# A change to a kernel

A Trainium2 kernel in Tile for eight cores. Each change is traced through the code before it is run; then its result is given, and at the end why.

## The reference

~~~python
import numpy as np
import jax
import jax.numpy as jnp
def _softmax(x, axis=-1):
    return jax.nn.softmax(x, axis=axis)
def _gelu(x):
    return jax.nn.gelu(x, approximate=True)
def _silu(x):
    return jax.nn.silu(x)
def _sigmoid(x):
    return jax.nn.sigmoid(x)
def _layernorm(x, axis=-1, eps=1e-05):
    m = jnp.mean(x, axis=axis, keepdims=True)
    v = jnp.var(x, axis=axis, keepdims=True)
    return (x - m) / jnp.sqrt(v + eps)
def _scatter_add(tgt, idx, src, axis=0):
    return tgt.at[idx].add(src)
def _segment_sum(src, seg, n):
    return jax.ops.segment_sum(src, seg, n)
kernel_name = 'mk_prb_d1_jaxref_r8_6bd542'
def setup_float32(seed: int=0):
    np.random.seed(seed)
    _w = jnp.asarray
    def _L0_attn_setup():
        import jax, jax.numpy as jnp
        import numpy as np
        import math
        EMBED_DIM = 128
        NDIM = 2
        SCALE = math.sqrt(1.0 / NDIM)
        def _ema_kernel(delta, alpha, beta, gamma, length):
            p = jax.nn.sigmoid(delta)
            a = jax.nn.sigmoid(alpha)
            q = 1.0 - p * a
            t = jnp.arange(length, dtype=q.dtype)
            vander = t[None, None, :] * jnp.log(q)
            kernel = p * beta * jnp.exp(vander)
            return jnp.einsum('dnl,dn->dl', kernel, gamma * SCALE)
        key = jax.random.key(0)
        ks = jax.random.split(key, 6)
        B, S, D, N = (4, 1024, EMBED_DIM, NDIM)
        x = jax.random.normal(ks[0], (B, S, D), dtype=jnp.float32)
        delta = 0.2 * jax.random.normal(ks[1], (D, N, 1), dtype=jnp.float32)
        alpha = 0.2 * jax.random.normal(ks[2], (D, N, 1), dtype=jnp.float32)
        val = jnp.where(jnp.arange(N) % 2 == 1, -1.0, 1.0).reshape(N, 1).astype(jnp.float32)
        beta = 0.02 * jax.random.normal(ks[3], (D, N, 1), dtype=jnp.float32) + val
        gamma = jax.random.normal(ks[4], (D, N), dtype=jnp.float32)
        omega = jax.random.normal(ks[5], (D,), dtype=jnp.float32)
        return {'x': x, 'delta': delta, 'alpha': alpha, 'beta': beta, 'gamma': gamma, 'omega': omega}
    _L0_attn_in = _L0_attn_setup()
    def _L0_ffn_setup():
        import jax, jax.numpy as jnp
        import numpy as np
        B, S, H, F, E, R, TOPK = (4, 256, 128, 512, 4, 4, 2)
        def _more_forward(x, Wg, bg, W1, b1, W2, b2):
            b, s, h = x.shape
            cur = x
            for r in range(R):
                flat = cur.reshape(-1, h)
                logits = flat @ Wg[r] + bg[r]
                vals, idx = jax.lax.top_k(logits, TOPK)
                w = jax.nn.softmax(vals, axis=-1)
                cw = jnp.sum(jax.nn.one_hot(idx, E, dtype=flat.dtype) * w[..., None], axis=1)
                hmid = jax.nn.gelu(jnp.einsum('nh,ehf->enf', flat, W1) + b1[:, None, :])
                y = jnp.einsum('enf,efh->enh', hmid, W2) + b2[:, None, :]
                out = jnp.einsum('ne,enh->nh', cw, y)
                cur = cur + out.reshape(b, s, h)
            return cur
        key = jax.random.key(0)
        ks = jax.random.split(key, 8)
        scale = 0.02
        return {'x': jax.random.normal(ks[0], (B, S, H), dtype=jnp.float32), 'Wg': jax.random.normal(ks[1], (R, H, E), dtype=jnp.float32) * scale, 'bg': jnp.zeros((R, E), dtype=jnp.float32), 'W1': jax.random.normal(ks[2], (E, H, F), dtype=jnp.float32) * scale, 'b1': jnp.zeros((E, F), dtype=jnp.float32), 'W2': jax.random.normal(ks[3], (E, F, H), dtype=jnp.float32) * scale, 'b2': jnp.zeros((E, H), dtype=jnp.float32)}
    _L0_ffn_in = _L0_ffn_setup()
    _d = {'L0_attn_x': _L0_attn_in['x'], 'L0_attn_delta': _L0_attn_in['delta'], 'L0_attn_alpha': _L0_attn_in['alpha'], 'L0_attn_beta': _L0_attn_in['beta'], 'L0_attn_gamma': _L0_attn_in['gamma'], 'L0_attn_omega': _L0_attn_in['omega'], 'L0_ffn_Wg': _L0_ffn_in['Wg'], 'L0_ffn_bg': _L0_ffn_in['bg'], 'L0_ffn_W1': _L0_ffn_in['W1'], 'L0_ffn_b1': _L0_ffn_in['b1'], 'L0_ffn_W2': _L0_ffn_in['W2'], 'L0_ffn_b2': _L0_ffn_in['b2']}
    _x0 = _d['L0_attn_x']
    _d['L0_attn_x'] = jax.random.normal(jax.random.fold_in(jax.random.key(0), 1), (8, 512, 128), dtype=_x0.dtype)
    del _x0
    return _d
def reference_float32(L0_attn_x, L0_attn_delta, L0_attn_alpha, L0_attn_beta, L0_attn_gamma, L0_attn_omega, L0_ffn_Wg, L0_ffn_bg, L0_ffn_W1, L0_ffn_b1, L0_ffn_W2, L0_ffn_b2):
    def _L0_attn_ref(x, delta, alpha, beta, gamma, omega):
        import jax, jax.numpy as jnp
        import numpy as np
        import math
        EMBED_DIM = 128
        NDIM = 2
        SCALE = math.sqrt(1.0 / NDIM)
        def _ema_kernel(delta, alpha, beta, gamma, length):
            p = jax.nn.sigmoid(delta)
            a = jax.nn.sigmoid(alpha)
            q = 1.0 - p * a
            t = jnp.arange(length, dtype=q.dtype)
            vander = t[None, None, :] * jnp.log(q)
            kernel = p * beta * jnp.exp(vander)
            return jnp.einsum('dnl,dn->dl', kernel, gamma * SCALE)
        B, S, D = x.shape
        residual = x * omega
        xt = jnp.transpose(x, (0, 2, 1))
        k = _ema_kernel(delta, alpha, beta, gamma, S)
        n = 2 * S
        k_f = jnp.fft.rfft(k.astype(jnp.float32), n=n)
        x_f = jnp.fft.rfft(xt.astype(jnp.float32), n=n)
        out = jnp.fft.irfft(x_f * k_f, n=n)[..., :S]
        out = out.astype(x.dtype)
        return jax.nn.silu(jnp.transpose(out, (0, 2, 1)) + residual)
    def _L0_ffn_ref(x, Wg, bg, W1, b1, W2, b2):
        import jax, jax.numpy as jnp
        import numpy as np
        B, S, H, F, E, R, TOPK = (4, 256, 128, 512, 4, 4, 2)
        def _more_forward(x, Wg, bg, W1, b1, W2, b2):
            b, s, h = x.shape
            cur = x
            for r in range(R):
                flat = cur.reshape(-1, h)
                logits = flat @ Wg[r] + bg[r]
                vals, idx = jax.lax.top_k(logits, TOPK)
                w = jax.nn.softmax(vals, axis=-1)
                cw = jnp.sum(jax.nn.one_hot(idx, E, dtype=flat.dtype) * w[..., None], axis=1)
                hmid = jax.nn.gelu(jnp.einsum('nh,ehf->enf', flat, W1) + b1[:, None, :])
                y = jnp.einsum('enf,efh->enh', hmid, W2) + b2[:, None, :]
                out = jnp.einsum('ne,enh->nh', cw, y)
                cur = cur + out.reshape(b, s, h)
            return cur
        return _more_forward(x, Wg, bg, W1, b1, W2, b2)
    x = L0_attn_x
    xn = _layernorm(x, axis=-1)
    x = x + _L0_attn_ref(xn, L0_attn_delta, L0_attn_alpha, L0_attn_beta, L0_attn_gamma, L0_attn_omega) + _L0_ffn_ref(xn, L0_ffn_Wg, L0_ffn_bg, L0_ffn_W1, L0_ffn_b1, L0_ffn_W2, L0_ffn_b2)
    return x
_drawn_inputs = setup_float32
def setup_float32(seed=0):
    import zlib
    import numpy as np
    out = dict(_drawn_inputs(seed))
    spreads = {'L0_ffn_bg': (0.0, 0.1), 'L0_ffn_b1': (0.0, 0.336), 'L0_ffn_b2': (0.0, 0.1)}
    factors = {'L0_attn_delta': 3.118, 'L0_attn_alpha': 3.766, 'L0_attn_beta': 8.0}
    for name, (base, spread) in spreads.items():
        noise = np.random.default_rng([zlib.crc32(name.encode()), seed]).standard_normal(out[name].shape)
        drawn = base * np.exp(spread * noise) if base else spread * noise
        out[name] = jnp.asarray(drawn.astype(out[name].dtype))
    for name, factor in factors.items():
        out[name] = (out[name] * factor).astype(out[name].dtype)
    return out
def setup_inputs():
    return {k: jnp.asarray(v).astype(jnp.bfloat16) for k, v in setup_float32(0).items()}
def reference(**inputs):
    out = reference_float32(**{k: v.astype(jnp.float32) for k, v in inputs.items()})
    return jax.tree.map(lambda v: v.astype(jnp.bfloat16), out)
~~~

## The kernel

This version passes the check below.

~~~python
from contextlib import ExitStack
import concourse.bass as bass
from concourse import mybir
from concourse.kernels.custom_comms.operand import get_peer_info
from concourse.libnrt import ArmIdentity
from concourse.masks import make_identity
BF = mybir.dt.bfloat16
F32 = mybir.dt.float32
ALU = mybir.AluOpType
ACTF = mybir.ActivationFunctionType
ENG = mybir.EngineType
P = 128
C = 4
E = 4
J = 4
R = 4
ORDER = (1, 2, 3, 0)
LASTE = ORDER[-1]
ARMS = 128
def input_shard_spec():
    return {"L0_attn_x": (("core_a", "core_b", "hbm"), None, None)}
def rank0_of(arm):
    base = arm.logical - arm.logical % 8
    for k in range(ARMS):
        a = ArmIdentity(k, n=ARMS)
        if a.logical == base:
            return a.pa
    raise AssertionError
def kernel(tc, ins, outs):
    nc = tc.nc
    out = outs[0]
    with ExitStack() as ctx:
        const = ctx.enter_context(tc.sbuf_pool(name="const", bufs=1))
        work = ctx.enter_context(tc.sbuf_pool(name="work", bufs=2))
        hpool = ctx.enter_context(tc.sbuf_pool(name="hpool", bufs=6))
        ps_h = ctx.enter_context(tc.psum_pool(name="ps_h", bufs=4))
        ps_y = ctx.enter_context(tc.psum_pool(name="ps_y", bufs=2))
        ps_c = ctx.enter_context(tc.psum_pool(name="ps_c", bufs=1))
        ps_m = ctx.enter_context(tc.psum_pool(name="ps_m", bufs=1))
        x_sb = const.tile([P, C, P], BF, name="x_sb")
        xin = ins["L0_attn_x"][0].rearrange("(p c) d -> p c d", c=C)
        w1 = const.tile([P, E, 512], BF, name="w1")
        w2 = const.tile([P, E, J, P], BF, name="w2")
        prm = const.tile([P, 9], BF, name="prm")
        b1 = const.tile([P, E, J], BF, name="b1")
        wg = const.tile([P, R, E], BF, name="wg")
        bgb = const.tile([P, R, E], BF, name="bgb")
        b2r = const.tile([P, P], BF, name="b2r")
        bd = const.tile([P, C, P], BF, name="bd")
        ident = const.tile([P, P], BF, name="ident")
        every = [const.tile([P, 7, 256], BF, name=f"every{h}") for h in range(2)]
        def load_w(e):
            nc.sync.dma_start(w1[:, e, :], ins["L0_ffn_W1"][e])
            nc.sync.dma_start(w2[:, e], ins["L0_ffn_W2"][e].rearrange("(p j) h -> p j h", j=J))
        nc.sync.dma_start(x_sb[:, 0:2, :], xin[:, 0:2, :])
        nc.sync.dma_start(x_sb[:, 2:4, :], xin[:, 2:4, :])
        load_w(ORDER[0])
        nc.sync.dma_start(b1[:], ins["L0_ffn_b1"].rearrange("e (p j) -> p e j", j=J))
        nc.sync.dma_start(wg[:], ins["L0_ffn_Wg"].rearrange("r h e -> h r e"))
        nc.sync.dma_start(bgb[:].rearrange("p r e -> p (r e)"), ins["L0_ffn_bg"].rearrange("(o r) e -> o (r e)", o=1).to_broadcast([P, R * E]))
        nc.sync.dma_start(prm[:, 0:2], ins["L0_attn_delta"].rearrange("d n o -> d (n o)"))
        nc.sync.dma_start(prm[:, 2:4], ins["L0_attn_alpha"].rearrange("d n o -> d (n o)"))
        load_w(ORDER[1])
        nc.sync.dma_start(prm[:, 4:6], ins["L0_attn_beta"].rearrange("d n o -> d (n o)"))
        nc.sync.dma_start(prm[:, 6:8], ins["L0_attn_gamma"][:, :])
        nc.sync.dma_start(prm[:, 8:9], ins["L0_attn_omega"].rearrange("(d o) -> d o", o=1))
        warm = const.tile([P, P], BF, name="warm")
        nc.vector.memset(warm[:], 0.0)
        eps = const.tile([P, 1], F32, name="eps")
        nc.vector.memset(eps[:], 1e-5)
        nc.vector.memset(b2r[:], 0.0)
        make_identity(nc, ident[:])
        nc.vector.memset(every[0][:], 0.0)
        nc.gpsimd.memset(every[1][:], 0.0)
        nc.gpsimd.memset(bd[:], 0.0)
        sel = const.tile([P, P], BF, name="sel")
        nc.gpsimd.memset(sel[:], 0.0)
        for g in range(4):
            nc.gpsimd.memset(sel[32 * g : 32 * g + 1, :], 1.0)
        cwpad = const.tile([P, C, 32], BF, name="cwpad")
        nc.gpsimd.memset(cwpad[:], 0.0)
        for g in range(4):
            nc.sync.dma_start(b2r[32 * g : 32 * g + E, :], ins["L0_ffn_b2"][:, :])
        load_w(ORDER[2])
        load_w(ORDER[3])
        cc = ctx.enter_context(tc.collective(replica_groups=[list(range(8))], shared_outs=[every[0][:], every[1][:]], sems=2))
        b1f = const.tile([P, E, J], F32, name="b1f")
        curbank = ps_c.tile([P, 512], F32, name="curbank")
        curps = [curbank[:, h * 256 : h * 256 + 256] for h in range(2)]
        base = const.tile([P, C, P], F32, name="base")
        xn = const.tile([P, C, P], BF, name="xn")
        q = const.tile([P, 2], F32, name="q")
        cf = const.tile([P, 3], F32, name="cf")
        diag = const.tile([P, 3, P], BF, name="diag")
        sc = const.tile([P, 2, 512], BF, name="sc")
        xt = const.tile([P, P, C], BF, name="xt")
        xt2 = xt[:].rearrange("h p c -> h (p c)")
        ms = tc.manual_schedule(engines={ENG.PE, ENG.Activation, ENG.DVE})
        ctx.enter_context(ms)
        wps = ps_m.tile([P, 4, P], F32, name="wps", tag="m")
        for i in range(9):
            nc.tensor.matmul(wps[:], warm[:], warm[:].rearrange("p (o m) -> p o m", o=1).to_broadcast([P, 4, P]), start=(i == 0), stop=(i == 8), skip_group_check=True)
        gdum = work.tile([P, 1], F32, name="gdum")
        nc.scalar.activation(gdum[:], eps[:], ACTF.Sqrt)
        st = work.tile([P, C, 6], F32, name="st")
        mv = work.tile([P, C, 2], F32, name="mv")
        rstd = work.tile([P, C], F32, name="rstd")
        for half in range(2):
            cs = (2 * half, 2 * half + 1)
            for c in cs:
                nc.vector.bn_stats(st[:, c, :], x_sb[:, c, :])
            for c in cs:
                nc.vector.bn_aggr(mv[:, c, :], st[:, c, :])
            nc.scalar.activation(rstd[:, cs[0] : cs[0] + 2], mv[:, cs[0] : cs[0] + 2, 1], ACTF.Sqrt, bias=eps[:])
        for half in range(2):
            cs = (2 * half, 2 * half + 1)
            nc.vector.reciprocal(rstd[:, cs[0] : cs[0] + 2], rstd[:, cs[0] : cs[0] + 2])
            for c in cs:
                nc.vector.tensor_scalar(xn[:, c, :], x_sb[:, c, :], mv[:, c, 0:1], rstd[:, c : c + 1], ALU.subtract, ALU.mult)
        nc.scalar.activation(gdum[:], eps[:], ACTF.Gelu_apprx_tanh)
        curT = None
        def new_cur():
            nonlocal curT
            curT = work.tile([P, 512], BF, name="curT")
        def tr(src_c, half, first=False):
            for i in range(2):
                nc.tensor.matmul(curps[half][:, i * P : (i + 1) * P], src_c(2 * half + i), ident[:], start=(first and half == 0 and i == 0), stop=True, skip_group_check=True)
        def copy_cur(half):
            nc.vector.tensor_copy(curT[:, half * 256 : half * 256 + 256], curps[half])
        new_cur()
        for half in range(2):
            tr(lambda c: xn[:, c, :], half, first=True)
            copy_cur(half)
            if half == 0:
                nc.vector.tensor_copy(b1f[:], b1[:])
        units = []
        for e in ORDER:
            if e in (ORDER[0], LASTE):
                for half in range(2):
                    for j in range(J):
                        units.append((e, j, half))
            else:
                for j in range(J):
                    units.append((e, j, None))
        NU = len(units)
        all_units = [(r,) + u for r in range(R) for u in units]
        hps = {}
        cur_of = {}
        ytile = {}
        cwt = {}
        def span(half):
            return (0, 512) if half is None else (half * 256, half * 256 + 256)
        def emit_w1(k):
            r, e, j, half = all_units[k]
            a, b = span(half)
            t = ps_h.tile([P, 512], F32, name="h_ps")
            nc.tensor.matmul(t[:, 0 : b - a], w1[:, e, j::J], curT[:, a:b], start=True, stop=True)
            hps[k] = t
        hmt = {}
        cwb = {}
        def emit_act(k):
            r, e, j, half = all_units[k]
            a, b = span(half)
            hm = hpool.tile([P, 512], BF, name="hm")
            nc.scalar.activation(hm[:, 0 : b - a], hps.pop(k)[:, 0 : b - a], ACTF.Gelu_apprx_tanh, bias=b1f[:, e, j : j + 1])
            hmt[k] = hm
        def emit_scale(k):
            r, e, j, half = all_units[k]
            sm = hpool.tile([P, 256], BF, name="sm")
            nc.vector.tensor_tensor(sm[:], hmt[k][:, 0:256], cwb[r][:, half * 256 : half * 256 + 256], ALU.mult)
            hmt[k] = sm
        def emit_w2(k):
            r, e, j, half = all_units[k]
            hm = hmt.pop(k)
            if e == LASTE and r < R - 1:
                nc.tensor.matmul(curps[half], w2[:, e, j, :], hm[:], start=False, stop=True, skip_group_check=True)
                return
            key = (r, e, half if e == LASTE else None)
            first = key not in ytile
            if first:
                ytile[key] = ps_y.tile([P, C, P], F32, name="y_ps")
            y = ytile[key]
            a, b = span(half)
            cs = range(a // P, b // P)
            for c in cs:
                yc = c - (2 * half if e == LASTE else 0)
                nc.tensor.matmul(y[:, yc, :], hm[:, c * P - a : c * P - a + P], w2[:, e, j, :], start=(first and c == cs[0]), stop=(j == J - 1), skip_group_check=True)
        lgps = {}
        def emit_logits(r, half):
            if half == 0:
                lgps[r] = ps_m.tile([P, C, E], F32, name="lg_ps", tag="m")
            for c in (2 * half, 2 * half + 1):
                nc.tensor.matmul(lgps[r][:, c, :], curT[:, c * P : (c + 1) * P], wg[:, r, :], start=(c == 0), stop=True, skip_group_check=True)
        gate = {}
        def emit_gate1(r):
            lg = work.tile([P, C, E], F32, name="lg")
            nc.vector.tensor_tensor(lg[:], lgps[r][:], bgb[:, r : r + 1, :].to_broadcast([P, C, E]), ALU.add)
            hi = work.tile([P, C, 2], F32, name="hi")
            lo = work.tile([P, C, 2], F32, name="lo")
            nc.vector.tensor_tensor(hi[:], lg[:, :, 0:2], lg[:, :, 2:4], ALU.max)
            nc.vector.tensor_tensor(lo[:], lg[:, :, 0:2], lg[:, :, 2:4], ALU.min)
            m = work.tile([P, C, 4], F32, name="m")
            nc.vector.tensor_tensor(m[:, :, 0], hi[:, :, 0], hi[:, :, 1], ALU.max)
            nc.vector.tensor_tensor(m[:, :, 1], hi[:, :, 0], hi[:, :, 1], ALU.min)
            nc.vector.tensor_tensor(m[:, :, 2], lo[:, :, 0], lo[:, :, 1], ALU.max)
            nc.vector.tensor_tensor(m[:, :, 1], m[:, :, 1], m[:, :, 2], ALU.max)
            nc.vector.tensor_tensor(m[:, :, 2], m[:, :, 0], m[:, :, 1], ALU.add)
            d = work.tile([P, C, E], F32, name="d")
            nc.vector.scalar_tensor_tensor(d[:], lg[:], 2.0, m[:, :, 2:3].to_broadcast([P, C, E]), ALU.mult, ALU.subtract)
            msk = work.tile([P, C, E], F32, name="msk")
            nc.vector.tensor_tensor(msk[:], lg[:], m[:, :, 1:2].to_broadcast([P, C, E]), ALU.is_ge)
            gate[r] = (d, msk)
        def emit_gate_act(r):
            d, msk = gate[r]
            t = work.tile([P, C, E], F32, name="t")
            nc.scalar.activation(t[:], d[:], ACTF.Tanh, scale=0.5)
            gate[r] = (t, msk)
        def emit_gate2(r):
            t, msk = gate[r]
            nc.vector.tensor_scalar(t[:], t[:], 0.5, 0.5, ALU.mult, ALU.add)
            cw = work.tile([P, C, E], F32, name="cw")
            nc.vector.tensor_tensor(cw[:], t[:], msk[:], ALU.mult)
            nc.vector.tensor_copy(cwpad[:, :, 0:E], cw[:])
            gate[r] = cw
        def emit_bd():
            ct = work.tile([P, C, 32], BF, name="ct")
            nc.vector.transpose(ct[:], cwpad[:])
            for g in range(4):
                gs = slice(32 * g, 32 * g + 32)
                nc.gpsimd.tensor_copy(bd[gs, :, gs], ct[gs, :, :])
        def emit_b2(half):
            nc.tensor.matmul(curps[half], b2r[:], bd[:, 2 * half : 2 * half + 2, :], start=False, stop=True, skip_group_check=True)
        def emit_cwb(r):
            t = ps_m.tile([P, 512], F32, name="cb_ps", tag="m")
            nc.tensor.matmul(t[:], sel[:], bd[:].rearrange("p c n -> p (c n)"), start=True, stop=True)
            s_ = work.tile([P, 512], BF, name="cwb")
            nc.vector.tensor_copy(s_[:], t[:])
            cwb[r] = s_
        bz = {}
        def emit_curtok(c):
            if c == 0:
                bz[0] = ps_m.tile([P, C, P], F32, name="bz", tag="m")
            nc.tensor.matmul(bz[0][:, c, :], curT[:, c * P : (c + 1) * P], ident[:], start=(c == 0), stop=False, skip_group_check=True)
        def emit_bz():
            for c in range(C):
                nc.tensor.matmul(bz[0][:, c, :], bd[:, c, :], b2r[:], start=False, stop=True, skip_group_check=True)
        prod = {}
        def emit_prod(r, e):
            y = ytile[(r, e, None)]
            pr = work.tile([P, C, P], BF, name=f"pr{e}")
            nc.vector.tensor_tensor(pr[:], y[:], gate[r][:, :, e : e + 1].to_broadcast([P, C, P]), ALU.mult)
            prod[(r, e)] = pr
        def emit_sum_half(r, half):
            e = ORDER[2]
            y = ytile[(r, e, None)]
            t = work.tile([P, 2, P], BF, name=f"sh{half}")
            for i in range(2):
                c = 2 * half + i
                nc.vector.scalar_tensor_tensor(t[:, i, :], y[:, c, :], gate[r][:, c, e : e + 1], S01[r][:, c, :], ALU.mult, ALU.add)
            prod[(r, half)] = t
        def emit_add(r, a, b, name):
            s = work.tile([P, C, P], BF, name=name)
            nc.vector.tensor_tensor(s[:], a[:], b[:], ALU.add)
            return s
        S01 = {}
        zt = {}
        def attn_params():
            th = work.tile([P, 4], F32, name="th")
            nc.scalar.activation(th[:], prm[:, 0:4], ACTF.Tanh, scale=0.5)
            sg = work.tile([P, 4], F32, name="sg")
            nc.gpsimd.tensor_scalar(sg[:], th[:], 0.5, 0.5, ALU.mult, ALU.add)
            nc.gpsimd.tensor_tensor(q[:], sg[:, 0:2], sg[:, 2:4], ALU.mult)
            nc.gpsimd.tensor_scalar(q[:], q[:], -1.0, 1.0, ALU.mult, ALU.add)
            nc.gpsimd.tensor_tensor(cf[:, 0:2], sg[:, 0:2], prm[:, 4:6], ALU.mult)
            nc.gpsimd.tensor_tensor(cf[:, 0:2], cf[:, 0:2], prm[:, 6:8], ALU.mult)
            nc.gpsimd.tensor_scalar(cf[:, 0:2], cf[:, 0:2], 0.5 * (0.5**0.5), None, ALU.mult)
            nc.gpsimd.tensor_scalar(cf[:, 2:3], prm[:, 8:9], 0.5, None, ALU.mult)
            for n in range(3):
                nc.gpsimd.tensor_scalar(diag[:, n, :], ident[:], cf[:, n : n + 1], None, ALU.mult)
        def attn_scan(n):
            nc.vector.tensor_tensor_scan(sc[:, n, :], q[:, n : n + 1].to_broadcast([P, 512]), xt2, 0.0, ALU.mult, ALU.add)
        def attn_pe(c):
            if c == 0:
                zt["z"] = ps_m.tile([P, C, P], F32, name="z_ps", tag="m")
            for n in range(3):
                src = xt2 if n == 2 else sc[:, n, :]
                nc.tensor.matmul(zt["z"][:, c, :], src[:, c::C], diag[:, n, :], start=(c == 0 and n == 0), stop=(n == 2), skip_group_check=True)
        def attn_act():
            tz = work.tile([P, C, P], F32, name="tz")
            nc.scalar.activation(tz[:], zt["z"][:], ACTF.Tanh)
            zt["t"] = tz
        def attn_dve():
            tz = zt["t"]
            nc.vector.scalar_tensor_tensor(tz[:], tz[:], 1.0, zt["z"][:], ALU.add, ALU.mult)
            nc.gpsimd.tensor_tensor(base[:], x_sb[:], tz[:], ALU.add)
        res = [const.tile([P, 2, P], BF, name=f"res{h}") for h in range(2)]
        def final_half(half):
            y = ytile[(R - 1, LASTE, half)]
            cw = gate[R - 1]
            for i in range(2):
                c = 2 * half + i
                nc.vector.scalar_tensor_tensor(res[half][:, i, :], y[:, i, :], cw[:, c, LASTE : LASTE + 1], base[:, c, :], ALU.mult, ALU.add)
        LA = 4
        emit_w1(0)
        nc.gpsimd.tensor_copy(xt[:, :, 0:2], curT[:, 0:256].rearrange("h (c p) -> h p c", c=2))
        emit_w1(1)
        emit_logits(0, 0)
        emit_w1(2)
        emit_w1(3)
        emit_logits(0, 1)
        nc.gpsimd.tensor_copy(xt[:, :, 2:4], curT[:, 256:512].rearrange("h (c p) -> h p c", c=2))
        emit_gate1(0)
        NT = len(all_units)
        for k in range(NT):
            r, e, j, half = all_units[k]
            i = k % NU
            last = r == R - 1
            emit_act(k)
            if r == 0 and i == 1:
                attn_params()
            if i == 8:
                emit_gate_act(r)
                emit_gate2(r)
            if r == 2 and i == 11:
                attn_act()
                attn_dve()
            if not last and i == 16:
                emit_sum_half(r, 0)
            if not last and i >= 16:
                emit_scale(k)
            if not last and i == 20:
                new_cur()
                copy_cur(0)
            if not last and i == 21:
                emit_sum_half(r, 1)
            if k + LA < NT and not last and i >= 16:
                emit_w1(k + LA)
            if not last and i == 23:
                emit_logits(r + 1, 0)
            emit_w2(k)
            if not last and i == 23:
                copy_cur(1)
            if k + LA < NT and (last or i < 16):
                emit_w1(k + LA)
            if i == 0 and r > 0:
                emit_logits(r, 1)
                emit_gate1(r)
            if r == 2 and 4 <= i <= 7:
                attn_pe(i - 4)
            if last and 3 <= i <= 6:
                emit_curtok(i - 3)
            if r == 0 and i == 5:
                attn_scan(0)
            if r == 1 and i == 5:
                attn_scan(1)
            if i == 9:
                emit_bd()
                emit_prod(r, ORDER[0])
            if i == 11:
                emit_prod(r, ORDER[1])
                S01[r] = emit_add(r, prod[(r, ORDER[0])], prod[(r, ORDER[1])], "s01")
            if last:
                if i == 12:
                    emit_bz()
                    nc.vector.tensor_tensor(base[:], base[:], bz[0][:], ALU.add)
                    nc.vector.tensor_tensor(base[:], base[:], S01[r][:], ALU.add)
                if i == 15:
                    emit_prod(r, ORDER[2])
                    nc.vector.tensor_tensor(base[:], base[:], prod[(r, ORDER[2])][:], ALU.add)
                if i in (19, 23):
                    final_half(i // 23)
                continue
            if i == 11:
                emit_cwb(r)
            if i in (17, 22):
                emit_b2(i // 22)
                h = i // 22
                sh = prod[(r, h)]
                tr(lambda c: sh[:, c - 2 * h, :], h)
        for arm in tc.SwitchCoreId([ENG.Pool], n=ARMS):
            rank = arm.logical % 8
            root = rank0_of(arm)
            if rank == 0:
                cc.wait_entry_barrier(synchronizes=[])
                for h in range(2):
                    cc.wait_inc(cc.sems[h], sum(bin(m).count("1") for m in masks_to(arm)), acquire=[every[h][:]])
            else:
                info = get_peer_info(arm.pa, root)
                for h in range(2):
                    cc.remote_dma(every[h][:, rank - 1, :], res[h][:].rearrange("p c h -> p (c h)"), remote_sem=cc.sems[h], pid=info.peer_pid, routing_id=info.peer_routing_id, dma_engine_mask=info.peer_dma_mask)
        outv = out.rearrange("b (p c) d -> p b (c d)", c=C)
        for h in range(2):
            cols = slice(h * 256, h * 256 + 256)
            nc.scalar.dma_start(outv[:, 0, cols], res[h][:].rearrange("p c h -> p (c h)"))
            nc.sync.dma_start(outv[:, 1:8, cols], every[h][:])
def masks_to(root_arm):
    res = []
    for k in range(ARMS):
        a = ArmIdentity(k, n=ARMS)
        if a.logical // 8 == root_arm.logical // 8 and a.logical % 8:
            res.append(get_peer_info(a.pa, root_arm.pa).peer_dma_mask)
    assert len(res) == 7
    return res
~~~

## The check

Each version is built for the chip and then run in the instruction-level simulator with its race detector on. The run must end, and the outputs must be finite and agree with the reference within bounds. A version can fail by a data race, a semaphore race, a deadlock, NaN or inf, wrong values, a read of memory that it has not written, or a refusal by the build. The simulator fills memory that was never written with NaN and refuses most reads of bytes that still belong to an earlier tile. Tile gives a tile its slot at its first write; tiles of one tag take their slots in the order in which the code first writes them, while other ready work may be reordered; a deadlock over slots is found when the kernel is built.

## Change 1, to the kernel above

~~~diff
--- before.py
+++ after.py
@@ -167,7 +167,7 @@
         def emit_scale(k):
             r, e, j, half = all_units[k]
             sm = hpool.tile([P, 256], BF, name="sm")
-            nc.vector.tensor_tensor(sm[:], hmt[k][:, 0:256], cwb[r][:, half * 256 : half * 256 + 256], ALU.mult)
+            (nc.gpsimd if j < 2 else nc.vector).tensor_tensor(sm[:], hmt[k][:, 0:256], cwb[r][:, half * 256 : half * 256 + 256], ALU.mult)
             hmt[k] = sm
         def emit_w2(k):
             r, e, j, half = all_units[k]
@@ -250,14 +250,11 @@
             pr = work.tile([P, C, P], BF, name=f"pr{e}")
             nc.vector.tensor_tensor(pr[:], y[:], gate[r][:, :, e : e + 1].to_broadcast([P, C, P]), ALU.mult)
             prod[(r, e)] = pr
-        def emit_sum_half(r, half):
+        def emit_sum(r, c):
             e = ORDER[2]
-            y = ytile[(r, e, None)]
-            t = work.tile([P, 2, P], BF, name=f"sh{half}")
-            for i in range(2):
-                c = 2 * half + i
-                nc.vector.scalar_tensor_tensor(t[:, i, :], y[:, c, :], gate[r][:, c, e : e + 1], S01[r][:, c, :], ALU.mult, ALU.add)
-            prod[(r, half)] = t
+            if c == 0:
+                prod[(r, "t")] = work.tile([P, C, P], BF, name="s012")
+            nc.vector.scalar_tensor_tensor(prod[(r, "t")][:, c, :], ytile[(r, e, None)][:, c, :], gate[r][:, c, e : e + 1], S01[r][:, c, :], ALU.mult, ALU.add)
         def emit_add(r, a, b, name):
             s = work.tile([P, C, P], BF, name=name)
             nc.vector.tensor_tensor(s[:], a[:], b[:], ALU.add)
@@ -324,24 +321,39 @@
             if r == 2 and i == 11:
                 attn_act()
                 attn_dve()
-            if not last and i == 16:
-                emit_sum_half(r, 0)
-            if not last and i >= 16:
+            if last or i < 16:
+                emit_w2(k)
+                if k + LA < NT:
+                    emit_w1(k + LA)
+            else:
+                if i == 16:
+                    emit_sum(r, 0)
+                    emit_sum(r, 1)
                 emit_scale(k)
-            if not last and i == 20:
-                new_cur()
-                copy_cur(0)
-            if not last and i == 21:
-                emit_sum_half(r, 1)
-            if k + LA < NT and not last and i >= 16:
+                if i == 20:
+                    new_cur()
+                    emit_sum(r, 2)
+                    copy_cur(0)
+                    emit_sum(r, 3)
                 emit_w1(k + LA)
-            if not last and i == 23:
-                emit_logits(r + 1, 0)
-            emit_w2(k)
-            if not last and i == 23:
-                copy_cur(1)
-            if k + LA < NT and (last or i < 16):
-                emit_w1(k + LA)
+                if i in (17, 21):
+                    emit_b2(i // 21)
+                if i in (18, 22):
+                    s012 = prod[(r, "t")]
+                    tr(lambda c: s012[:, c, :], i // 22)
+                if i == 18:
+                    emit_w2(k - 2)
+                if i == 19:
+                    for kk in range(k - 2, k + 1):
+                        emit_w2(kk)
+                if i == 23:
+                    emit_logits(r + 1, 0)
+                if i >= 20:
+                    emit_w2(k)
+                if i == 23:
+                    copy_cur(1)
+            if r == 2 and 4 <= i <= 7:
+                attn_pe(i - 4)
             if i == 0 and r > 0:
                 emit_logits(r, 1)
                 emit_gate1(r)
@@ -372,11 +384,6 @@
                 continue
             if i == 11:
                 emit_cwb(r)
-            if i in (17, 22):
-                emit_b2(i // 22)
-                h = i // 22
-                sh = prod[(r, h)]
-                tr(lambda c: sh[:, c - 2 * h, :], h)
         for arm in tc.SwitchCoreId([ENG.Pool], n=ARMS):
             rank = arm.logical % 8
             root = rank0_of(arm)
~~~

### Trace

1. The hunks in order.
- `emit_scale`: units with `j < 2` move from DVE to Pool. Touches `hm`, `cwb` and `sm`, all SBUF.
- `emit_sum_half` becomes `emit_sum(r, c)`: one `s012` tile [P, 4, P] in place of `sh0`/`sh1`.
- Main loop: before the last round, `emit_w2` for the LASTE units i = 16 to 18 is delayed. `emit_b2` moves to i = 17 and 21 and `tr` to 18 and 22, and sums 2 and 3 move to i = 20. Two lines, `if r == 2 and 4 <= i <= 7:` and `attn_pe(i - 4)`, are added ahead of `if i == 0 and r > 0:`. Touches `curbank`, tags `h_ps`, `y_ps`, `m`, `sm`.
- Loop tail: the old `emit_b2`/`tr` block is deleted.

2. Pool scaling. Is the operand legal? `hmt[k]` is an `hpool` tile and `cwb[r]` is `s_`, a `work` tile copied out of PSUM by `nc.vector.tensor_copy(s_[:], t[:])`. `sm` is also in `hpool`. The Trainium skill's PSUM page bars GpSimd from PSUM, and no operand lies there. The Pool write of `sm` and its TensorE reader go through tracked tiles, so Tile supplies the semaphore. Legal and ordered.

3. Slots of `sm`. Bufs are 6. At i = 16, 17, 18, 19 four tiles are written. `emit_w2(16)` is at i = 18 and 17 to 19 follow at i = 19. At i = 20 to 23 each unit is consumed in its own trip. At most four are live. `hm` is released after `emit_scale` for these units, and a unit with i < 16 is consumed in its own trip. No slot shortage.

4. Does the delayed chain on `curps[0]` stay complete before it is copied? The PE order for half 0 is `emit_b2(0)` at 17, `tr` with c = 0, 1 at 18 then `emit_w2(16)`, then 17, 18, 19 at i = 19. `copy_cur(0)` at i = 20 comes after all of them in program order. For half 1: b2 at 21, `tr` at 22, w2(20) to w2(23) in trips 20 to 23, and `copy_cur(1)` after w2(23). Every contribution appears once, and all have `start=False` onto bits set by the opening `tr(..., first=True)`. Complete.

5. Is `s012` written before it is read? `emit_sum(r, 0)` and `(r, 1)` at i = 16 precede the read at 18. `emit_sum(r, 2)` and `(r, 3)` at i = 20 precede the read at 22. The `c == 0` call makes the tile. `y` for ORDER[2] is finished by `emit_w2` at i = 15, since that trip takes the `i < 16` branch. `S01[r]` dates from i = 11. Each slice has its writer.

6. Could the fixed DVE, PE and ACT orders cycle? At i = 20 DVE runs `emit_sum(r, 2)` and then `copy_cur(0)`, which waits for w2(19). That needs the scale of 19, issued by DVE a trip earlier, and of 17, issued by Pool. `emit_w1(k + LA)` at i = 20 needs the new `curT[:, 0:256]`, which is written by that copy just above. The four PSUM `h_ps` slots free in `emit_act` order, one trip ahead of each `emit_w1(k + 4)`. `y_ps` with two slots: ORDER[2]'s tile is last read at i = 20, and the next tile needing its slot is first written at i = 8 of the next round. No cycle.

7. `emit_w1` at i = 16 to 19 fetches units 20 to 23 of the same round, through the old `curT`, since `new_cur()` comes only at 20. At 20 to 23 it fetches units 0 to 3 of the next round, all with half 0 because ORDER[0] is split. Half 1's units 4 to 7 are fetched at i = 0 to 3 of the next round, after `copy_cur(1)`. The indices agree. In the last round `k + LA < NT` guards the call.

8. The added `attn_pe` lines. Was the old call removed? The hunk ends at the context line `emit_gate1(r)`. In the kernel the next lines are `if r == 2 and 4 <= i <= 7:` and `attn_pe(i - 4)`, and no hunk deletes them. A move would have shown a minus. The third hunk takes 24 old lines to 39 and the second takes 14 to 11, a net of +12, which matches the last hunk's 372 to 384. Hence the untouched copy remains, and each trip at r = 2, i = 4 to 7 calls `attn_pe` twice.

9. Running it. i = 4, first call: c = 0, so `zt["z"]` becomes tile A in tag `m`. Three matmuls go to slice 0, the first with `start=True`. Second call: c = 0 again, so a fresh tile B replaces A in `zt`. A's only accessors are three PE matmuls, so its single slot is released and B takes it. B's first matmul has `start=True`, which clears the bank's bits. Slice 0 of B holds the correct sum of n = 0, 1, 2. No deadlock and no read of A.

10. i = 5, first call: c = 1, and `start=(c == 0 and n == 0)` is False. Slice 1's bits are clear, so n = 0 overwrites and n = 1, 2 add: the correct z. Second call: again c = 1 with `start` False, but the bits are now set. The PSUM page states that a matmul without `first_mm` accumulates where the bit is set. All three products are added once more, so slice 1 is 2z. Trips i = 6 and 7 do the same to slices 2 and 3.

11. Does anything undo the doubling? `attn_act` at i = 11 takes `Tanh` of `zt["z"]` and `attn_dve` forms `(tanh + 1) * z` from the same tile. The coefficients carry a factor of one half (`0.5 * (0.5**0.5)`, and `0.5` for omega), so the right result is silu of 2z. With z doubled, chunks 1 to 3 get silu of twice the argument. That goes into `base` and straight to `res`. The attention term has order-one inputs (normalised x, omega drawn from a unit normal), so three quarters of the tokens are off by order one. Nothing becomes NaN or inf.

12. Remaining places. The last round's use of `bz` and `final_half` is unchanged. The deleted tail block's work reappears at 17/21 and 18/22 as in step 4. `s012` adds [P, 4, P] bf16 in two buffers while `sh0` and `sh1` together give back the same bytes, so space does not grow.

13. Weighing. Pool scaling, slots, engine orders and the `curps` chain close. The doubled `attn_pe` is deterministic on every schedule: PE keeps its order, the bits are set, and `skip_group_check=True` is passed on those matmuls, so the group check is skipped. No earlier fault competes. The forecast is finite, wrong values in chunks 1 to 3 of every core's tokens.

Verdict before the run: it gives wrong values (chance of passing: 3 in 100).

### Result

The version gave wrong values.

~~~text
AssertionError: relative error 8.047432e-01 > 2e-2
assert 0.8047431827973777 < 0.02
~~~

## Trying a fix

Steps 8 to 10 found this fault. The relative error 8.047432e-01 against 2e-2 fits step 10's slices 1 to 3 of `zt["z"]` holding 2z. One `attn_pe(i - 4)` per trip is needed; the added copy goes, since the original still stands.

~~~diff
--- before.py
+++ after.py
@@ -353,6 +353,4 @@
                 if i == 23:
                     copy_cur(1)
-            if r == 2 and 4 <= i <= 7:
-                attn_pe(i - 4)
             if i == 0 and r > 0:
                 emit_logits(r, 1)
~~~

Each chunk now gets three products once, in one `z_ps` tile, so all four slices hold z. The removal adds no tile or wait. What remains is a second fault behind the first: the delayed `emit_w2`, or Pool's `sm` writes. Recounted, four `sm` tiles fit six slots, `copy_cur(0)` follows w2(19), and `s012` takes the bytes of `sh0` and `sh1`. A pass is likely. Chance of passing: 93 in 100.

The patched version passed the check.

The run confirms that one `attn_pe` call per chunk removes the wrong values; the patched version was not run on a chip. The patch cures the fault and gives up no part of the change: Pool scaling, `s012` and the delayed `emit_w2` stay, though no run tested them alone. Deleting the lower copy of the two lines instead would also leave one call per trip.

## Why change 1 failed

The rule comes from the Trainium skill's PSUM page: a matmul without `first_mm` adds where the `has_written` bit is set and overwrites where it is clear. Before the change each slice of `z_ps` received its three products once per bank clearing, from a single call. By that page, measured on trn2, a chip would add twice as well and raise no error (not run).

The trace in hindsight. The forecast was right. Step 8 decided it, and its line count (24 to 39, 14 to 11, net +12, 372 to 384) recounts correctly. Steps 9 to 11 hold as well.

Step 6 has one false phrase: the `h_ps` slots free "one trip ahead of each `emit_w1(k + 4)`". `emit_act(k)` opens the same trip k that issues `emit_w1(k + LA)`. Its conclusion stands, because the act comes first within that trip.

The patched version passed with the Pool scaling, `s012` and the delayed `emit_w2` in place, which settles the doubts of steps 2 to 7 for the simulator.

To carry over. When an edit rewrites a loop body and re-adds a call as moved, check that the old call is marked deleted. A repeated PSUM group without a fresh `start` adds its products a second time where the `has_written` bits are still set and the group check is skipped.
